# A change to a kernel

A Trainium2 kernel in raw Bass. Each change is traced through the code before it is run; then its result is given, and at the end why.

## The inputs

From the reference program:

~~~python
kernel_name = 'mk_prb_d1_jaxref_r4_88d2cc'
~~~

The reference program's inputs, by name, type and shape:

~~~text
L0_attn_x: float32 [16, 512, 256]
L0_attn_Wq: float32 [256, 256]
L0_attn_Wk: float32 [256, 256]
L0_attn_Wv: float32 [256, 256]
L0_attn_Wo: float32 [256, 256]
L0_attn_qn_w: float32 [16]
L0_attn_kn_w: float32 [16]
L0_ffn_centroids: float32 [8, 256]
L0_ffn_ln_g: float32 [256]
L0_ffn_ln_b: float32 [256]
L0_ffn_w1: float32 [8, 256, 1024]
L0_ffn_b1: float32 [8, 1024]
L0_ffn_w2: float32 [8, 1024, 256]
L0_ffn_b2: float32 [8, 256]
~~~

## The kernel

This version passes the check below. Parts that the changes do not touch are left out, as marked.

~~~python
import numpy as np
import concourse.bass as bass
from concourse import mybir
from contextlib import ExitStack
F32 = mybir.dt.float32
F32R = mybir.dt.float32r
BF16 = mybir.dt.bfloat16
I32 = mybir.dt.int32
U32 = mybir.dt.uint32
ALU = mybir.AluOpType
ACT = mybir.ActivationFunctionType
AX = mybir.AxisListType
B, N, D = 16, 512, 256
# ... lines 14 to 17 left out
P = 128
NT = T // P
CH = N // P
# ... lines 21 to 44 left out
XB = 3
# ... lines 46 to 81 left out
def scored(at):
    if at == 2 * (B - SCORE_FROM):
        return B - 1
    return SCORE_FROM + at // 2 if at in range(0, 2 * (B - 1 - SCORE_FROM), 2) else None
# ... lines 86 to 88 left out
def qk_at(nb, i):
    return PERIODS * (nb - 2) + 6 + i if i < 2 else PERIODS * (nb - 1) + i - 2
# ... lines 91 to 100 left out
def attention_and_routing(nc, a, out, k, ctx):
# ... lines 102 to 113 left out
    def sem(name):
        return ctx.enter_context(nc.semaphore(name))
# ... lines 116 to 130 left out
    xb = [sb(f"xb{i}", [P, CH, D]) for i in range(XB)]
    st = [sb(f"st{i}", [P, CH, 6]) for i in range(2)]
    mv = [sb(f"mv{i}", [P, CH, 2]) for i in range(2)]
    xshift = sb("xshift", [P, CH])
    veps = [sb(f"veps{i}", [P, CH]) for i in range(2)]
    rstd = [sb(f"rstd{i}", [P, CH]) for i in range(2)]
# ... lines 137 to 148 left out
    ssq = sb("ssq", [P, 64])
    lg = sb("lg", [P, 64])
    rs = [sb(f"rs{u}", [P, 64]) for u in range(2)]
    full = sb("full", [P, 2, N])
    hi = sb("hi", [P, 2, N], F32R)
    lo = sb("lo", [P, 2, N], F32R)
    stack = {n: [sb(f"st{n}{u}", [P, 4, N], F32R) for u in range(2)] for n in "qk"}
# ... lines 156 to 183 left out
    zero = sb("zero", [P, NT])
# ... lines 185 to 190 left out
    slot_div = sb("slot_div", [P, NT], I32)
    slot_p = sb("slot_p", [P, NT], BF16)
    slot_t = sb("slot_t", [P, NT], BF16)
    iota = sb("iota", [P, P])
    iota_h = sb("iota_h", [P, NT], BF16)
    S = [ps(f"S{i}", [P, 2, N]) for i in range(2)]
    pv = ps("pv", [P, N])
    W = [ps(f"W{i}", [P, N]) for i in range(2)]
    R = ps("R", [P, N])
    c_w = {n: sem(f"c_load_{n}") for n in "qkvo"}
# ... lines 201 to 208 stand in the diff
    s_proj, s_raw, s_sq, s_ssq, s_lg, s_rs, s_rk, s_rsq, s_rq, s_full, s_hi, s_lo = (
        sem(f"s_{n}") for n in ("proj", "raw", "sq", "ssq", "lg", "rs", "rk", "rsq", "rq", "full", "hi", "lo"))
    s_part = {(n, part): sem(f"s_part_{n}_{part}") for n in "qk" for part in ("hi", "lo")}
    s_stack = [sem(f"s_stack{u}") for u in range(2)]
    s_vp, s_v, s_qk, s_exp, s_pv, s_oT, s_rden, s_otok, s_on, s_onh, s_onl, s_wo, s_ao = (
        sem(f"s_{n}") for n in ("vp", "v", "qk", "exp", "pv", "oT", "rden", "otok", "on", "onh", "onl", "wo", "ao"))
    s_out = [sem(f"s_out{i}") for i in range(2)]
    g_mm, g_red, g_neg, g_turn, g_shf, g_shh, g_shl, g_out, g_in, g_zero = (
        sem(f"g_{n}") for n in ("mm", "red", "neg", "turn", "shf", "shh", "shl", "out", "in", "zero"))
    r_split, r_key, r_ge, r_pc, r_cnt, r_dg, r_best, r_ch, r_tie, r_sel, r_rank, r_place, r_last, r_iota, r_eq, r_hot, r_order, r_kept = (
        sem(f"r_{n}") for n in ("split", "key", "ge", "pc", "cnt", "dg", "best", "ch", "tie", "sel", "rank", "place", "last",
                                "iota", "eq", "hot", "order", "kept"))
    land = {n: xT[6 + i][:, 0, :].rearrange("p (d f) -> p d f", d=KD) for i, n in enumerate("qkvo")}
    offb = onf[:, 0:KD * P].rearrange("p (d f) -> p d f", d=KD)
    hot_p, hot_t = ([xT[8 + i // 2][:, i % 2, :].bitcast(BF16) if j == 0 else xT[6 + i // 2][:, i % 2, :].bitcast(BF16)
                     for i in range(HOT)] for j in range(2))
    hot_p, hot_t = ([h.rearrange("p (t q s) -> p t q s", t=COLS // 2, s=2) for h in hs] for hs in (hot_p, hot_t))
    hot_e = [xb[0][:, i, :].bitcast(BF16).rearrange("p (t q s) -> p t q s", t=COLS // 2, s=2) for i in range(2)]
    iota_r = xb[0][:, 2, 0:P].bitcast(BF16).rearrange("p (q s) -> p q s", s=2)
    word, part = (xb[2][:, 2, NT * i:NT * (i + 1)].bitcast(I32) for i in range(2))
    low = xb[2][:, 0:2, :].rearrange("p c d -> p (c d)").rearrange("p (e t) -> p e t", e=E)
    high_key, low_key = R[:, 5 * NT:6 * NT], R[:, 6 * NT:7 * NT]
    best, rank = R[:, NT - 1:NT], R[:, 7 * NT:8 * NT]
# ... lines 232 to 238 stand in the diff
        e.dma_start(xb[m % XB][:, :, :], x_batch[m]).then_inc(s_x[m % XB], 16)
    def load_first_x(e, half):
        at = slice(2 * half, 2 * half + 2)
        e.dma_start(xb[0][:, at, :], x_batch[0][:, at, :]).then_inc((s_x[0], c_x0)[half], 16)
    def put_part(e, nb, u, n, part):
        i = "qk".index(n)
        done = 2 * (2 * nb + u) + (1 if n == "k" else 2)
        e.wait_ge(s_hi if part == "hi" else s_lo, done)
        if nb and part == "hi" and n == "k":
            e.wait_ge(s_stack[u], 96 * nb)
        e.dma_start(parts_dram[u, i, ("hi", "lo").index(part)],
                    (hi if part == "hi" else lo)[:, i, :].bitcast(F32)).then_inc(s_part[n, part], 16)
    def put_parts(e, nb, u):
        for n in "kq":
            put_part(e, nb, u, n, "hi")
            put_part(e, nb, u, n, "lo")
    def stack_rows(e, u, n, part, r, pairs=slice(0, 4), done=None):
        src = parts_dram[u, "qk".index(n), part].rearrange("(p e) n -> e p n", e=2 * DH)
        e.dma_start(stack[n][u][r:P:4, pairs, :].bitcast(F32), src[:, pairs, :]).then_inc(done or s_stack[u], 16)
    def get_stack(e, nb, u):
        if nb:
            e.wait_ge(s_qk, HS * (nb - 1) + 16 * u + 16)
        elif u:
            e.wait_ge(c_blank, 1)
        half = 16 * (2 * nb + u + 1)
        e.wait_ge(s_part["k", "hi"], half)
        stack_rows(e, u, "k", 0, 0)
        stack_rows(e, u, "k", 0, 2)
        e.wait_ge(s_part["k", "lo"], half)
        stack_rows(e, u, "k", 1, 1)
        e.wait_ge(s_part["q", "hi"], half)
        stack_rows(e, u, "q", 0, 0)
# ... lines 271 to 292 stand in the diff
        put_part(e, 0, 0, "q", "lo")
        e.wait_ge(s_part["k", "hi"], 16)
        e.wait_ge(s_part["k", "lo"], 16)
        e.wait_ge(s_part["q", "hi"], 16)
        e.wait_ge(s_part["q", "lo"], 16)
        stack_rows(e, 0, "k", 0, 0, then)
        stack_rows(e, 0, "k", 0, 2, then)
        stack_rows(e, 0, "k", 1, 1, then)
        stack_rows(e, 0, "q", 0, 0, then)
        stack_rows(e, 0, "q", 0, 1, then)
        stack_rows(e, 0, "q", 1, 2, then)
    def shift_sync(e, n, u):
        at = [(i, h, 64 * h + 4 * i + 3) for i in range(2) for h in range(2)]
        src = [shift_dram[i].rearrange("(p e c) q -> e p (c q)", e=2, c=CH) for i in range(2)]
        e.dma_start(shift_dram.rearrange("i r (a b) -> (i r a) b", b=NT), zero[:, :]).then_inc(g_zero, 16)
        e.wait_ge(g_zero, 80 * n + 16)
        for i, h, row in at:
            e.dma_start(stack["q"][u][row:row + 1, :, :].bitcast(F32), src[i][h:h + 1]).then_inc(g_zero, 16)
# ... lines 311 to 315 left out
        for i, h, row in at:
            e.dma_start(stack["q"][u][row:row + 1, :, :].bitcast(F32), src[i][h:h + 1]).then_inc(g_in, 16)
        e.wait_ge(g_in, 64 * (n + 1))
    def sync_program(e, x):
# ... lines 320 to 326 left out
        for dst, src in ((tokens[:, :], a["tokens"]), (cand[:, :, :], a["cand"]), (iota[:, :], a["iota"])):
            e.dma_start(dst, src).then_inc(c_table, 16)
# ... lines 329 to 332 left out
        for b in range(B):
            nb = b + 1
            with e.If(needed > 0):
                shift_sync(e, 2 * b, 0)
            put_parts(e, b, 1)
            get_stack(e, b, 1)
            with e.If(needed > 0):
                shift_sync(e, 2 * b + 1, 1)
            if nb < B:
                put_parts(e, nb, 0)
                get_stack(e, nb, 0)
            if b == B - 2:
# ... lines 345 to 350 stand in the diff
            e.wait_ge(s_sT, m)
        to = S[m][:, d, :] if m < 2 else R[:, :]
        for c in range(CH):
            ins = e.transpose(to[:, c * P:(c + 1) * P], xb[m % XB][:, c, d * P:(d + 1) * P], k["ident"][:, :])
        ins.then_inc(s_turn, 1)
    def score_x(e, m):
        e.wait_ge(s_xT, 2 * m + 2)
        if m == 0:
            e.wait_ge(c_gain, 2)
        elif m == 1:
# ... lines 361 to 367 left out
    def project_qk(e, nb, i):
        u, n = i // 2, "qk"[i % 2]
        e.wait_ge(s_xl, 1 if nb == 0 else 2 * nb + 2)
        if i >= 2:
            e.wait_ge(s_raw, 4 * nb + turn_of(nb, i) - 1)
        elif nb >= 3:
            e.wait_ge(s_ao, 2 * (nb - 3) + i + 1)
        elif nb:
            e.wait_ge(s_v, 2 * (nb - 1) + turn_of(nb - 1, i) + 1)
        for j in range(6):
            d, (pw, px) = j // 3, PRODUCTS[j % 3]
            if nb == 0 and j == 3:
                e.wait_ge(s_xl, 2)
            ins = e.matmul(W[i % 2][:, :], w[n][pw][:, d, u * P:(u + 1) * P], (xh, xl)[px][nb % 2][:, d, :],
                           start=(j == 0), stop=(j == 5))
        ins.then_inc(s_proj, 1)
# ... lines 384 to 402 left out
        for c in range(2):
            at = (2 * i + c) * P
            for j in range(6):
                u, (px, pw) = j // 3, PRODUCTS[j % 3]
                ins = e.matmul(W[i][:, c * D:(c + 1) * D], (onh, onl)[px][:, u, at:at + P], w["o"][pw][:, u, :],
                               start=(j == 0), stop=(j == 5))
        ins.then_inc(s_wo, 1)
    def heads(e, b, hs):
        n = HS * b + hs
# ... lines 412 to 419 stand in the diff
        if n >= 2:
            e.wait_ge(s_exp, n - 1)
        for h in range(2):
            ins = e.matmul(S[n % 2][:, h, :], stack["k"][u][64 * h:64 * h + 64, p, c * P:(c + 1) * P],
                           stack["q"][u][64 * h:64 * h + 64, p, :], start=True, stop=True)
        ins.then_inc(s_qk, 1)
    def weigh(e, t):
        b, u, g, c = t // 16, t // 8 % 2, t // 4 % 2, t % 4
        e.wait_ge(s_exp, 2 * t + 2)
# ... lines 429 to 432 left out
        if t == 0:
            e.wait_ge(c_ocs, 1)
# ... lines 435 to 438 left out
    def shift_tensor(e, n, u):
        e.wait_ge(g_zero, 80 * (n + 1))
        for i in range(16):
# ... lines 442 to 444 left out
            for h in range(2):
                ins = e.matmul(S[i % 2][:, h, :], stack["q"][u][64 * h:64 * h + 64, p, c * P:(c + 1) * P],
                               stack["k"][u][64 * h:64 * h + 64, p, :], start=True, stop=True)
# ... lines 448 to 452 left out
    def route_tensor(e, ex, i):
# ... lines 454 to 463 left out
        elif i < STEPS:
# ... lines 465 to 477 left out
    def tensor_program(e, x):
# ... lines 479 to 481 left out
        for i in (1, 0, 3, 2):
            e.wait_ge(c_hi, 2 - i % 2)
            e.wait_ge(c_lo, 2 - i % 2)
            project_qk(e, 0, i)
# ... lines 486 to 491 left out
        project_v(e, 0, 0)
        score_x(e, 0)
        e.wait_ge(c_offb, 1)
        e.wait_ge(c_pv, 1)
        for d in range(KD):
            ins = e.matmul(pv[:, 0:E], offb[:, d, :], cent[:, d, :], start=(d == 0), stop=(d == KD - 1))
        ins.then_inc(c_oc, 1)
        e.wait_ge(c_below, 3)
        e.wait_ge(c_pool, 1)
# ... lines 501 to 508 stand in the diff
                at = PERIODS * b + kk
                if kk % 4 == 0:
# ... lines 511 to 525 stand in the diff
                    heads(e, b, 4 * kk + 1)
                    heads(e, b, 4 * kk + 2)
                if at:
                    weigh(e, 2 * at - 1)
                if scored(at - 3) is not None:
                    score_x(e, scored(at - 3))
                if at == PERIODS * B - 2:
                    x["turn"](e, 0, 0)
                    x["turn"](e, 0, 1)
                if not lean:
                    heads(e, b, 4 * kk + 2)
                heads(e, b, 4 * kk + 3)
                for m in (nb, nb + 1):
                    for i in range(4):
                        if m < B and qk_at(m, i) == at:
                            project_qk(e, m, i)
# ... lines 542 to 550 left out
                if scored(at - 1) is not None:
                    turn_x(e, scored(at - 1), 0)
                if scored(at - 2) is not None:
                    turn_x(e, scored(at - 2), 1)
# ... lines 555 to 577 left out
    def blank_stack(e):
        e.wait_ge(c_zero, 1)
        e.activation(stack["q"][1][:, :, :], zero[:, 0:1].unsqueeze(2).broadcast_to([P, 4, N]),
                     ACT.Copy).then_inc(c_blank, 1)
    def later_square(e, n):
        e.wait_ge(s_raw, 4 - n)
        e.wait_ge(c_ssq if n else s_ssq, 1)
        e.activation(sq[:, n, :], raw[1][:, n, :], ACT.Square).then_inc(s_sq, 1)
    def second_norm(e, cs):
        for c in cs:
            if c == 0:
                e.wait_ge(c_shift, 2)
                e.wait_ge(s_x[1], 16)
# ... lines 591 to 596 stand in the diff
            e.activation(xT[m][:, d, :], S[m][:, d, :], ACT.Copy).then_inc(s_xT, 1)
    def first_square(e, n):
        e.wait_ge(s_raw, 2 - n)
        e.activation(sq[:, n, :], raw[0][:, n, :], ACT.Square).then_inc(s_sq, 1)
    def first_inverse_rms(e, n):
        at = slice(32 * n, 32 * n + 32)
        summed, logs, done = (c_ssq, c_lg, c_rs) if n else (s_ssq, s_lg, s_rs)
        e.wait_ge(summed, 1)
        e.activation(lg[:, at], ssq[:, at], ACT.Ln, bias=eps_rms[:, 0:1], scale=1.0 / DH).then_inc(logs, 1)
        e.wait_ge(logs, 1)
        e.activation(rs[0][:, at], lg[:, at], ACT.Exp, scale=-0.5).then_inc(done, 1)
    def first_round(e, n):
        e.wait_ge(s_full, 2 - n)
        e.wait_ge(c_col, 1)
        e.activation(hi[:, n, :], full[:, n, :], ACT.Copy, scale=1.0 if n else wq_col[:, 0:1]).then_inc(s_hi, 1)
    def inverse_rms(e, nb, u):
        n = 2 * nb + u
        e.wait_ge(s_ssq, n + 1)
        if n:
            e.wait_ge(s_rs, n)
        e.activation(lg[:, :], ssq[:, :], ACT.Ln, bias=eps_rms[:, 0:1], scale=1.0 / DH).then_inc(s_lg, 1)
        e.wait_ge(s_lg, n + 1)
        if nb:
            e.wait_ge(s_rq, n - 1)
        e.activation(rs[u][:, :], lg[:, :], ACT.Exp, scale=-0.5).then_inc(s_rs, 1)
# ... lines 622 to 634 left out
    def scalar_program(e, x):
# ... lines 636 to 644 left out
        keep_first(e, 0)
        e.wait_ge(c_w["o"], 16)
        e.activation(w["o"][0][:, :, :], land["o"], ACT.Copy).then_inc(c_hi, 1)
        load_x(e, 3)
        first_square(e, 1)
        second_norm(e, (0, 1))
        first_inverse_rms(e, 1)
        second_norm(e, (2,))
        first_square(e, 0)
        second_norm(e, (3,))
        first_inverse_rms(e, 0)
        first_round(e, 1)
        round_first(e, 1)
# ... lines 658 to 669 stand in the diff
                at = PERIODS * b + kk
                if scored(at - 2) is not None:
                    evict_xT(e, scored(at - 2), 0)
                if scored(at - 3) is not None:
                    evict_xT(e, scored(at - 3), 1)
                    if scored(at - 3) + XB < B:
# ... lines 676 to 683 stand in the diff
                if at == 0:
                    load_x(e, 4)
# ... lines 686 to 691 stand in the diff
        x["first_gelus"](e)
        for i in range(2):
            evict_o(e, B - 1, i)
            put_out(e, B - 1, i)
    def moments(e, m):
# ... lines 697 to 702 stand in the diff
            ins = e.bn_stats(st[m % 2][:, c, :], xb[m % XB][:, c, :])
        ins.then_inc(s_bn, 1)
        e.wait_ge(s_bn, m + 1)
        for c in range(CH):
            ins = e.bn_aggr(mv[m % 2][:, c, :], st[m % 2][:, c, :])
        ins.then_inc(s_mv, 1)
        e.wait_ge(s_mv, m + 1)
        if m >= 2:
            e.wait_ge(s_rstd, m - 1)
# ... lines 712 to 718 stand in the diff
    def second_variance(e, m):
        i, n = m % 2, 3 * m
        if m >= 2:
            e.wait_ge(s_rstd2, m - 1)
        e.tensor_tensor(var2[i][:, :], rstd[i][:, :], rstd[i][:, :], ALU.mult).then_inc(s_v2, 1)
        e.wait_ge(s_v2, n + 1)
        e.tensor_tensor(var2[i][:, :], var2[i][:, :], mv[i][:, :, 1], ALU.mult).then_inc(s_v2, 1)
        e.wait_ge(s_v2, n + 2)
        e.tensor_scalar(var2[i][:, :], var2[i][:, :], LN_EPS, None, ALU.add).then_inc(s_v2, 1)
    def split_first(e, m):
        for d in range(KD):
            e.wait_ge(c_xh[m], d + 1)
            e.tensor_tensor(xl[m][:, d, :], S[m][:, d, :], xh[m][:, d, :].bitcast(F32), ALU.subtract).then_inc(s_xl, 1)
# ... lines 732 to 734 left out
    def first_sums(e, n):
        e.wait_ge(s_sq, 2 - n)
        e.tensor_reduce(ssq[:, 32 * n:32 * n + 32], sq[:, n, :].rearrange("p (r d) -> p r d", d=DH), AX.X,
                        ALU.add).then_inc(c_ssq if n else s_ssq, 1)
    def first_rest(e, n):
        e.wait_ge(s_hi, 2 - n)
        e.scalar_tensor_tensor(lo[:, n, :], full[:, n, :], 1.0 if n else wq_col[:, 0:1], hi[:, n, :].bitcast(F32),
                               ALU.mult, ALU.subtract).then_inc(s_lo, 1)
    def keep_score(e, m):
        e.wait_ge(s_sc, m + 1)
        if m:
            e.wait_ge(s_sm, m)
        e.transpose(sT[:, :, :].rearrange("p c e -> p (c e)"), R[:, 0:P]).then_inc(s_sT, 1)
        e.wait_ge(s_sT, m + 1)
        e.wait_ge(s_rstd2, m + 1)
        if m:
            e.wait_ge(s_score, m)
        e.tensor_tensor(sm[:, :, :], sT[:, :, 0:E], rstd2[m % 2][:, :].unsqueeze(2).broadcast_to([P, CH, E]),
                        ALU.mult).then_inc(s_sm, 1)
        e.wait_ge(s_sm, m + 1)
        e.tensor_tensor(scores[:, :, CH * m:CH * (m + 1)].rearrange("p e c -> p c e"), sm[:, :, :],
                        oc[:, :].unsqueeze(1).broadcast_to([P, CH, E]), ALU.add).then_inc(s_score, 1)
    def turn_raw(e, nb, i):
        u, n = i // 2, i % 2
        e.wait_ge(s_proj, 4 * nb + turn_of(nb, i) + 1)
        if nb:
            e.wait_ge(s_full, 2 * (2 * (nb - 1) + u) + 2)
        e.transpose(raw[u][:, n, :], W[n][:, :]).then_inc(s_raw, 1)
    def sum_squares(e, nb, u):
        n = 2 * nb + u
        e.wait_ge(s_sq, 2 * n + 2)
        if n:
            e.wait_ge(s_lg, n)
        e.tensor_reduce(ssq[:, :], sq[:, :, :].rearrange("p n (r d) -> p (n r) d", d=DH), AX.X, ALU.add).then_inc(s_ssq, 1)
    def turn_back(e, nb, u, n):
        done = 2 * nb + u
        if n == "k":
            e.wait_ge(s_rk, done + 1)
        else:
            e.wait_ge(s_rq, done + 1)
        if done:
            e.wait_ge(s_lo, 2 * (done - 1) + (1 if n == "k" else 2))
        i = "qk".index(n)
        e.transpose(full[:, i, :], raw[u][:, i, :]).then_inc(s_full, 1)
# ... lines 779 to 798 left out
    def shift_vector(e, n):
# ... lines 800 to 804 left out
        e.tensor_scalar(mx[:, :, :, :], mx[:, :, :, :], -1.0, None, ALU.mult).then_inc(g_neg, 1)
# ... lines 806 to 811 left out
    def split_scores(e, ex, j):
        bits, words, parts = word, scores[:, ex, :].bitcast(I32), part
# ... lines 814 to 819 left out
        elif j == 1:
            e.wait_ge(r_split, 6 * ex + 1)
            e.tensor_tensor(bits, bits, words, ALU.bitwise_xor).then_inc(r_split, 1)
        elif j == 2:
            e.wait_ge(r_split, 6 * ex + 2)
            e.tensor_scalar(parts, bits, LOW_BITS, None, ALU.arith_shift_right).then_inc(r_split, 1)
        elif j == 3:
            e.wait_ge(r_split, 6 * ex + 3)
            e.tensor_scalar(scores[:, ex, :], parts, UNIT, None, ALU.mult).then_inc(r_split, 1)
# ... lines 829 to 832 left out
    def ask(e, ex, i):
        n = STEPS * ex + i
        if i == 0:
# ... lines 836 to 838 left out
            e.scalar_tensor_tensor(high_key, taken[:, :], TAKEN, scores[:, ex, :], ALU.mult, ALU.add).then_inc(r_key, 1)
            e.memset(best[:, :], START).then_inc(r_key, 1)
            e.wait_ge(r_key, 4 * ex + 2)
        elif i == HIGH_STEPS:
# ... lines 843 to 854 left out
    def answer(e, ex, i):
# ... lines 856 to 859 left out
        e.scalar_tensor_tensor(best[:, :], digit[:, :], STEP[i], best[:, :], ALU.mult, ALU.add).then_inc(r_best, 1)
# ... lines 861 to 867 left out
    def choose_ties(e, ex):
        e.wait_ge(r_tie, ex + 1)
        e.tensor_scalar(need[:, :], R[:, 0:1], -1.0, float(C), ALU.mult, ALU.add).then_inc(r_place, 1)
        e.tensor_tensor_scan(csum[:, 1:1 + NT], R[:, 2 * NT:3 * NT], zero[:, :], 0.0, ALU.add, ALU.add).then_inc(r_place, 1)
# ... lines 872 to 874 left out
        e.scalar_tensor_tensor(tie[:, :], rank[:, :], need[:, 0:1], eq[:, :], ALU.is_lt, ALU.mult).then_inc(r_place, 1)
# ... lines 876 to 879 left out
    def place(e, ex):
# ... lines 881 to 885 left out
        e.tensor_tensor_scan(csum[:, 1:1 + NT], R[:, 2 * NT:3 * NT], zero[:, :], 0.0, ALU.add, ALU.add).then_inc(r_place, 1)
# ... lines 887 to 889 left out
        e.scalar_tensor_tensor(rank[:, :], rank[:, :], float(C * ex), sel[:, :], ALU.add, ALU.mult).then_inc(r_place, 1)
        e.wait_ge(r_place, n + 3)
        e.tensor_tensor(slot[:, :], slot[:, :], rank[:, :], ALU.add).then_inc(r_place, 1)
    def rest(e):
        e.wait_ge(r_sel, 2 * (E - 1))
        e.tensor_scalar(sel_last[:, :], taken[:, :], -1.0, 1.0, ALU.mult, ALU.add).then_inc(r_last, 1)
    def place_rest(e):
        e.wait_ge(r_rank, E)
        e.wait_ge(r_place, 8 * (E - 1))
        e.tensor_tensor_scan(csum[:, 1:1 + NT], R[:, 4 * NT:5 * NT], zero[:, :], 0.0, ALU.add, ALU.add).then_inc(r_last, 1)
# ... lines 900 to 902 left out
        e.scalar_tensor_tensor(rank_last[:, :], rank_last[:, :], float(C * (E - 1)), sel_last[:, :], ALU.add, ALU.mult).then_inc(r_last, 1)
# ... lines 904 to 912 left out
    def order_columns(e, i):
# ... lines 914 to 927 left out
        e.tensor_scalar(hot_t[i % HOT][:, :, 0:NT, :], hot_e[i % 2], tokens[:, 0:1], None, ALU.mult)
        e.tensor_tensor(hot_t[i % HOT][:, :, NT:2 * NT, :], hot_e[i % 2], pair(iota_h, NT), ALU.mult).then_inc(r_hot, 1)
    def keep_order(e):
# ... lines 931 to 933 left out
        e.scalar_tensor_tensor(k["order_rows"][:, :], R[:, NT:2 * NT], float(P), slot[:, :], ALU.mult, ALU.add).then_inc(r_kept, 1)
    def vector_program(e, x):
        e.memset(stack["q"][0][:, :, :].bitcast(F32), 0.0).then_inc(c_dve, 1)
# ... lines 937 to 939 left out
        e.memset(zero[:, :], 0.0).then_inc(c_zero, 1)
        e.memset(centg[:, :, :], 0.0).then_inc(c_gain, 1)
        moments(e, 0)
# ... lines 943 to 946 left out
        e.scalar_tensor_tensor(wq_row[:, :], qk_row[:, 0, :], SCALE, qk_row[:, 1, :], ALU.mult, ALU.mult).then_inc(c_wq, 1)
        e.scalar_tensor_tensor(wq_col[:, :], qk_col[:, 0:1], SCALE, qk_col[:, 1:2], ALU.mult, ALU.mult).then_inc(c_col, 1)
        e.wait_ge(c_gain, 1)
        e.tensor_tensor(centg[:, :, 0:E], cent[:, :, :], k["gain"][:, :].unsqueeze(2).broadcast_to([P, KD, E]),
                        ALU.mult).then_inc(c_gain, 1)
# ... lines 952 to 954 left out
        e.wait_ge(c_flag, 1)
        e.tensor_scalar(flag[:, :], flag_f[:, :], SAFE_BOUND / DH, None, ALU.is_gt).then_inc(c_flag, 1)
        split_first(e, 0)
        moments(e, 1)
        turn_raw(e, 0, 1)
        split_weights(e, "v")
        first_sums(e, 1)
        turn_raw(e, 0, 0)
        second_variance(e, 0)
# ... lines 964 to 983 stand in the diff
            nb = b + 1
            for kk in range(PERIODS):
                at = PERIODS * b + kk
                if kk % 4 == 0:
# ... lines 988 to 997 stand in the diff
                    e.wait_ge(c_table, 16 * TABLES)
                    e.memset(taken, 0.0)
                    for j in range(5):
                        split_scores(e, 0, j)
                if ex is not None and i == 0 and ex:
                    choose_ties(e, ex - 1)
                if ex is not None and i == 1 and ex:
                    place(e, ex - 1)
                if ex is not None and ex < E - 1:
                    if i:
                        answer(e, ex, i - 1)
                    if i < STEPS:
                        ask(e, ex, i)
                    else:
                        choose(e, ex)
                if ex == E - 1 and i == 0:
                    rest(e)
                if ex == E - 1 and i == 1:
# ... lines 1016 to 1022 stand in the diff
                if scored(at - 1) is not None:
                    norm_x(e, scored(at - 1))
# ... lines 1025 to 1033 stand in the diff
                if b and kk == 1:
                    turn_o(e, b - 1, 1)
                if kk == 5:
                    turn_o(e, b, 0)
                if b and kk == 0:
                    denominators(e, b - 1, 3)
                if kk in (2, 4, 6):
                    denominators(e, b, kk // 2 - 1)
                for u in range(2):
                    if nb < B and back_at(nb, u) == at:
                        turn_back(e, nb, u, "k")
                        turn_back(e, nb, u, "q")
# ... lines 1046 to 1064 left out
                if nb == B and kk == 6:
                    for d in range(KD):
                        x["first_affine"](e, d)
                    for d in range(KD):
                        x["split_n"](e, 0, d)
                if nb == B and kk == 7:
                    x["first_scale"](e, 1)
        denominators(e, B - 1, 3)
        turn_o(e, B - 1, 1)
    def first_power(e, m):
# ... lines 1075 to 1085 stand in the diff
        if m >= 2:
            e.wait_ge(s_sm, m - 1)
        e.tensor_tensor(rstd2[m % 2][:, :], var2[m % 2][:, :], k["half"][:, 0:CH], ALU.pow).then_inc(s_rstd2, 1)
    def split_x(e, nb):
        src, i = xT[nb % XRING], nb % 2
        e.wait_ge(s_xT, 2 * nb + 2)
        if nb >= 2:
            e.wait_ge(s_vp, 2 * (nb - 1))
        e.tensor_copy(xh[i][:, :, :], src[:, :, :]).then_inc(s_xh, 1)
        e.wait_ge(s_xh, nb - 1)
        for d in range(KD):
            e.tensor_tensor(xl[i][:, d, :], src[:, d, :], xh[i][:, d, :].bitcast(F32), ALU.subtract).then_inc(s_xl, 1)
    def square(e, nb, i):
# ... lines 1099 to 1102 left out
        e.tensor_tensor(sq[:, n, :], raw[u][:, n, :], raw[u][:, n, :], ALU.mult).then_inc(s_sq, 1)
    def scale_qk(e, nb, u):
        n = 2 * nb + u
        q, kk = (raw[u][:, i, :].rearrange("p (r d) -> p r d", d=DH) for i in range(2))
        e.wait_ge(s_rs, n + 1)
        e.tensor_tensor(kk, kk, rs[u][:, 32:64].unsqueeze(2).broadcast_to([P, 32, DH]), ALU.mult).then_inc(s_rk, 1)
        e.tensor_tensor(q, q, rs[u][:, 0:32].unsqueeze(2).broadcast_to([P, 32, DH]), ALU.mult).then_inc(s_rsq, 1)
        e.wait_ge(s_rsq, n)
        e.tensor_tensor(q, q, wq_row[:, :].unsqueeze(1).broadcast_to([P, 32, DH]), ALU.mult).then_inc(s_rq, 1)
    def first_scale_qk(e):
        q, kk = (raw[0][:, i, :].rearrange("p (r d) -> p r d", d=DH) for i in range(2))
        e.wait_ge(c_rs, 1)
        e.tensor_tensor(kk, kk, rs[0][:, 32:64].unsqueeze(2).broadcast_to([P, 32, DH]), ALU.mult).then_inc(s_rk, 1)
        e.wait_ge(s_rs, 1)
        e.tensor_tensor(q, q, rs[0][:, 0:32].unsqueeze(2).broadcast_to([P, 32, DH]), ALU.mult).then_inc(s_rq, 1)
    def split_qk(e, nb, u):
        half = 2 * nb + u
        for i, n in ((1, "k"), (0, "q")):
            done = 2 * half + 2 - i
            e.wait_ge(s_full, done)
# ... lines 1123 to 1129 stand in the diff
                e.wait_ge(s_part[n, "lo"], 16 * half)
            e.tensor_tensor(lo[:, i, :], full[:, i, :], hi[:, i, :].bitcast(F32), ALU.subtract).then_inc(s_lo, 1)
    def divide(e, b, q):
        n, g = 4 * b + q, q % 2
        e.wait_ge(s_rden, n + 1)
        if n >= 2:
            e.wait_ge(s_on, n // 2)
        e.tensor_tensor(otok[:, :, DH * g:DH * (g + 1)], oT[n % 2][:, :, 0:DH],
                        rden[n % 2][:, :].unsqueeze(2).broadcast_to([P, 16, DH]), ALU.mult).then_inc(s_otok, 1)
    def split_o(e, b, u):
# ... lines 1140 to 1146 left out
    def gpsimd_program(e, x):
        e.memset(k["eps_ln"][:, :], LN_EPS)
        e.memset(k["half"][:, :], -0.5).then_inc(c_below, 1)
        for i in range(2):
            e.memset(v[i][:, :, :, :], 1.0)
            ins = e.memset(stack["k"][i][:, :, :].bitcast(F32), 1.0)
        ins.then_inc(c_pool, 1)
        e.wait_ge(c_below, 1)
        first_power(e, 0)
        e.wait_ge(s_xn, 1)
        e.memset(below[:, :], 1.0).then_inc(c_below, 1)
        e.wait_ge(c_below, 2)
# ... lines 1159 to 1184 stand in the diff
                for u in range(2):
                    if nb < B and squares_at(nb, u) + 1 == at:
                        scale_qk(e, nb, u)
                if nb < B and (back_at(nb, 0) + 1 == at):
                    split_qk(e, nb, 0)
                if nb == B and kk == 2:
                    for c in range(CH):
                        x["gather"](e, 0, c)
                if kk in (2, 4, 6):
# ... lines 1194 to 1203 left out
                if nb < B and back_at(nb, 1) == at:
                    split_qk(e, nb, 1)
# ... lines 1206 to 1210 left out
    tiles = dict(xT=xT, xb=xb, xh=xh, xl=xl, stack=stack, prob=prob, sq=sq, full=full, hi=hi, lo=lo,
# ... lines 1212 to 1220 left out
def experts(nc, a, out, k, ctx, t):
    U = 2
# ... lines 1223 to 1225 left out
    G = 4
    def sb(name, shape, dt=F32):
        return ctx.enter_context(nc.sbuf_tensor(name, shape, dt))
    def sem(name):
        return ctx.enter_context(nc.semaphore(name))
# ... lines 1231 to 1238 left out
    g = [flat(t["xb"][1]), flat(t["xb"][2]), flat(t["xT"][8]), flat(t["xT"][9])]
# ... lines 1240 to 1242 left out
    nT = [t["nT"], [t["hi"], t["lo"]]]
    act = [flat(x) for x in t["act"]]
    hid = [[[t["stack"][n][u][:, j, :] for n in "kq" for j in range(4)] for u in range(2)],
# ... lines 1246 to 1251 left out
    mv = [sb(f"e_mv{u}", [P, CH, 2]) for u in range(G)]
# ... lines 1253 to 1257 left out
    xshift = [sb(f"e_xs{u}", [P, CH]) for u in range(G)]
# ... lines 1259 to 1264 left out
    f_const, f_one = sem("f_const"), sem("f_one")
    f_w1, f_w2, f_w1h, f_w1l, f_w2h, f_w2l = (sem(f"f_{n}") for n in ("w1", "w2", "w1h", "w1l", "w2h", "w2l"))
    f_b2 = [sem(f"f_b2{i}") for i in range(2)]
    f_g = [sem(f"f_g{u}") for u in range(G)]
    f_bn, f_mv, f_std, f_zs, f_zv, f_turn, f_nf, f_nh, f_nl, f_base = (
        sem(f"f_{n}") for n in ("bn", "mv", "std", "zs", "zv", "turn", "nf", "nh", "nl", "base"))
    f_up, f_act, f_hh, f_hv, f_hl, f_dn, f_y = (sem(f"f_{n}") for n in ("up", "act", "hh", "hv", "hl", "dn", "y"))
    f_rest = sem("f_rest")
    f_out = [sem(f"f_out{u}") for u in range(2)]
# ... lines 1274 to 1323 left out
    def layer_up(e, n, fc):
# ... lines 1325 to 1330 left out
        elif j % 2 == 0:
# ... lines 1332 to 1337 left out
    def layer_down(e, n, c, fc):
        if fc == 0 and CH * n + c >= 2:
            e.wait_ge(f_y, CH * n + c - 1)
        elif fc == 0 and c == 0:
# ... lines 1342 to 1350 left out
        ins = e.matmul(down[c % 2][:, 0:D], hid[n % 2][1][fc][:, tokens], both[:, 0:D], start=False, stop=(fc == NFC - 1),
                       skip_group_check=True)
# ... lines 1353 to 1382 left out
    def scale_scalar(e, n):
# ... lines 1384 to 1387 left out
        for c in range(2):
            ins = e.activation(z[:, c, :], g[u][:, c, :], ACT.Identity, bias=zshift[u][:, c:c + 1], scale=inv[u][:, 1, c:c + 1])
        ins.then_inc(f_zs, 1)
    def affine(e, n, d):
# ... lines 1392 to 1394 left out
        e.activation(nf[:, d, :], turned(n, d)[:, :], ACT.Identity, bias=k["offset"][:, d:d + 1],
                     scale=k["gain"][:, d:d + 1]).then_inc(f_nf, 1)
    def gelu(e, n, fc):
# ... lines 1398 to 1401 left out
        e.activation(act[fc % UP], up[fc % UP], ACT.Gelu_apprx_tanh,
                     bias=b1[:, n // U, fc:fc + 1]).then_inc(f_act, 1)
        if fc % 2:
# ... lines 1405 to 1407 left out
            elif n:
# ... lines 1409 to 1438 left out
    def moments(e, n, c):
        if c == 0:
            e.wait_ge(f_g[n % G], 16 * CH * (n // G + 1))
            if n:
                e.wait_ge(f_mv, n)
        ins = e.bn_stats(st[:, c, :], g[n % G][:, c, :])
        if c == CH - 1:
            ins.then_inc(f_bn, 1)
    def aggregate(e, n):
# ... lines 1448 to 1450 left out
        for c in range(CH):
            ins = e.bn_aggr(mv[n % G][:, c, :], st[:, c, :])
        ins.then_inc(f_mv, 1)
    def first_scale(e, n):
# ... lines 1455 to 1457 left out
        for c in range(CH):
            ins = e.tensor_scalar(z[:, c, :], g[n][:, c, :], mv[n][:, c, 0:1], inv[n][:, 1, c:c + 1], ALU.subtract, ALU.mult)
# ... lines 1460 to 1462 left out
    def first_affine(e, d):
# ... lines 1464 to 1466 left out
        e.tensor_scalar(nf[:, d, :], turned(0, d)[:, :], k["gain"][:, d:d + 1], k["offset"][:, d:d + 1],
                        ALU.mult, ALU.add).then_inc(f_nf, 1)
# ... lines 1469 to 1474 left out
    def scale_vector(e, n):
# ... lines 1476 to 1479 left out
        for c in range(2, CH):
            ins = e.tensor_scalar(z[:, c, :], g[u][:, c, :], mv[u][:, c, 0:1], inv[u][:, 1, c:c + 1], ALU.subtract, ALU.mult)
        ins.then_inc(f_zv, 1)
    def add_x(e, n):
# ... lines 1484 to 1488 left out
        for c in range(CH):
            e.scalar_tensor_tensor(g[u][:, c, :], g[u][:, c, :], xscale[u][:, c:c + 1], b2[ex % 2],
                                   ALU.mult, ALU.add).then_inc(f_base, 1)
    def split_n(e, n, d):
# ... lines 1493 to 1496 left out
        elif n:
            for part in t["s_part"].values():
                e.wait_ge(part, 32 * B)
# ... lines 1500 to 1502 left out
    def split_hid(e, n, fc):
# ... lines 1504 to 1506 left out
        else:
# ... lines 1508 to 1510 left out
            elif n:
# ... lines 1512 to 1515 left out
    def finish(e, n, c):
# ... lines 1517 to 1522 left out
        e.scalar_tensor_tensor(y[u][:, c, :], down[c % 2][:, D:2 * D], xshift[n % G][:, c:c + 1], g[n % G][:, c, :],
# ... lines 1524 to 1526 left out
    def first_moments(e, n):
        for c in range(CH):
            moments(e, n, c)
        aggregate(e, n)
    def vector_program(e):
# ... lines 1532 to 1539 left out
        for n in range(UNITS):
            ex = n // U
            for fc in range(NFC):
# ... lines 1543 to 1546 left out
                if n and n + 2 < UNITS and 1 <= fc <= CH:
                    moments(e, n + 2, fc - 1)
# ... lines 1549 to 1564 left out
    def gather(e, n, c):
# ... lines 1566 to 1568 left out
        elif n == 0:
# ... lines 1570 to 1581 left out
    def scales(e, n):
# ... lines 1583 to 1592 left out
        e.tensor_tensor(va[u][:, 0, :], mv[u][:, :, 1], k["eps_ln"][:, :], ALU.add).then_inc(f_std, 1)
        e.wait_ge(f_std, i + 1)
        e.tensor_tensor(va[u][:, 1, :], va[u][:, 0, :], k["eps_ln"][:, :], ALU.mult).then_inc(f_std, 1)
        e.wait_ge(f_std, i + 2)
        e.tensor_tensor(va[u][:, 1, :], va[u][:, 1, :], mv[u][:, :, 1], ALU.add).then_inc(f_std, 1)
# ... lines 1598 to 1600 left out
        e.tensor_tensor(nm[u][:, :], mv[u][:, :, 0], minus[:, :], ALU.mult).then_inc(f_std, 1)
        e.wait_ge(f_std, i + 5)
        e.tensor_tensor(zshift[u][:, :], nm[u][:, :], inv[u][:, 1, :], ALU.mult).then_inc(f_std, 1)
        e.tensor_tensor(xscale[u][:, :], inv[u][:, 0, :], one[:, :], ALU.add)
        e.tensor_tensor(xshift[u][:, :], nm[u][:, :], inv[u][:, 0, :], ALU.mult).then_inc(f_std, 1)
# ... lines 1606 to 1619 left out
def kernel(**inputs):
# ... lines 1621 to 1626 left out
    arrays = {
# ... lines 1628 to 1631 left out
        "qk_row": np.broadcast_to(np.stack([i["L0_attn_qn_w"], i["L0_attn_kn_w"]])[None], (P, 2, DH)),
        "qk_col": np.tile(np.stack([i["L0_attn_qn_w"], i["L0_attn_kn_w"]], 1), (P // DH, 1)),
# ... lines 1634 to 1654 left out
~~~

## The check

Each version is built for the chip and then run in the instruction-level simulator with its race detector on. The run must end, and the outputs must be finite and agree with the reference within bounds. A version can fail by a data race, a semaphore race, a deadlock, NaN or inf, wrong values, a read of memory that it has not written, or a refusal by the build. The simulator fills memory that was never written with NaN and refuses most reads of bytes that still belong to an earlier tile.

## Change 1, to the kernel above

~~~diff
--- before.py
+++ after.py
@@ -201,8 +201,9 @@
     c_const, c_hi, c_lo, c_wq, c_flag, c_gain, c_offb, c_oc, c_ocs, c_dve, c_pool, c_below, c_pv = (
         sem(f"c_{n}") for n in ("const", "hi", "lo", "wq", "flag", "gain", "offb", "oc", "ocs", "dve", "pool", "below", "pv"))
     c_xh = [sem(f"c_xh{m}") for m in range(2)]
-    c_x0, c_ssq, c_lg, c_rs, c_col, c_stack, c_table, c_zero, c_blank, c_shift = (
-        sem(f"c_{n}") for n in ("x0", "ssq", "lg", "rs", "col", "stack", "table", "zero", "blank", "shift"))
+    c_x0, c_ssq, c_lg, c_rs, c_col, c_table, c_zero, c_blank, c_shift, s_xs = (
+        sem(f"c_{n}") for n in ("x0", "ssq", "lg", "rs", "col", "table", "zero", "blank", "shift", "xs"))
+    c_stack = [sem(f"c_stack{p}") for p in range(2)]
     s_x = [sem(f"s_x{i}") for i in range(XB)]
     s_bn, s_mv, s_ve, s_rstd, s_v2, s_rstd2, s_xn, s_turn, s_xT, s_sc, s_sT, s_sm, s_score, s_xh, s_xl = (
         sem(f"s_{n}") for n in ("bn", "mv", "ve", "rstd", "v2", "rstd2", "xn", "turn", "xT", "sc", "sT", "sm", "score", "xh", "xl"))
@@ -232,7 +233,8 @@
     tie, taken = R[:, 3 * NT:4 * NT], R[:, 4 * NT:5 * NT]
     CONSTS = 6
     TABLES = 3
-    FIRST_ROWS = 12
+    FIRST_ROWS = 6
+    SHARED = range(2, 6)
     def load_x(e, m):
         if m >= XB:
             e.wait_ge(s_turn, 2 * (m - XB) + 2)
@@ -271,22 +273,25 @@
         stack_rows(e, u, "q", 0, 1)
         e.wait_ge(s_part["q", "lo"], half)
         stack_rows(e, u, "q", 1, 2)
-    def first_rows(e, n, part, r):
+    def first_row(e, n, part, r, p):
         i = "qk".index(n)
-        for p in range(2):
-            e.dma_start(stack[n][0][r:P:4, p, :].bitcast(F32),
-                        (hi if part == "hi" else lo)[32 * p:32 * p + 32, i, :].bitcast(F32)).then_inc(c_stack, 16)
+        e.dma_start(stack[n][0][r:P:4, p, :].bitcast(F32),
+                    (hi if part == "hi" else lo)[32 * p:32 * p + 32, i, :].bitcast(F32)).then_inc(c_stack[p], 16)
     def first_stack(e):
         then = slice(2, 4)
         e.wait_ge(c_pool, 1)
         e.wait_ge(s_hi, 1)
-        first_rows(e, "k", "hi", 0)
-        first_rows(e, "k", "hi", 2)
+        first_row(e, "k", "hi", 0, 0)
+        first_row(e, "k", "hi", 2, 0)
+        first_row(e, "k", "hi", 0, 1)
         e.wait_ge(s_lo, 1)
-        first_rows(e, "k", "lo", 1)
+        first_row(e, "k", "lo", 1, 0)
         e.wait_ge(c_dve, 1)
         e.wait_ge(s_lo, 2)
-        first_rows(e, "q", "lo", 2)
+        first_row(e, "q", "lo", 2, 0)
+        first_row(e, "k", "hi", 2, 1)
+        first_row(e, "k", "lo", 1, 1)
+        first_row(e, "q", "lo", 2, 1)
         put_part(e, 0, 0, "k", "hi")
         put_part(e, 0, 0, "k", "lo")
         put_part(e, 0, 0, "q", "hi")
@@ -345,6 +350,8 @@
                 x["load_first"](e)
     def turn_x(e, m, d):
         e.wait_ge(s_xn, m + 1)
+        if m in SHARED:
+            e.wait_ge(s_xs, m - 1)
         if m >= 2 and d:
             e.wait_ge(s_xT, 2 * m + 1)
         elif m >= 2:
@@ -412,8 +419,9 @@
         u, g, c, i = hs // 16, hs // 8 % 2, hs // 2 % 4, hs % 2
         p = 2 * g + i
         if n == 0:
-            e.wait_ge(c_stack, 16 * FIRST_ROWS)
+            e.wait_ge(c_stack[0], 16 * FIRST_ROWS)
         elif n == 1:
+            e.wait_ge(c_stack[1], 16 * FIRST_ROWS)
             e.wait_ge(s_xT, 4)
         elif hs % 16 == 0 or n == 8:
             e.wait_ge(s_stack[u], 96 * (b + 1))
@@ -501,8 +509,6 @@
         e.wait_ge(c_dve, 1)
         e.wait_ge(c_flag, 2)
         needed = e.value_load(flag[0:1, 0:1], min_val=0, max_val=1)
-        project_qk(e, 1, 0)
-        project_qk(e, 1, 1)
         for b in range(B):
             nb = b + 1
             for kk in range(PERIODS):
@@ -511,15 +517,20 @@
                     with e.If(needed > 0):
                         u = kk // 4
                         e.wait_ge(s_stack[u], 96 * (b + 1))
-                        e.wait_ge(c_stack, 16 * FIRST_ROWS)
+                        for landed in c_stack:
+                            e.wait_ge(landed, 16 * FIRST_ROWS)
                         e.wait_ge(s_xT, 4)
                         if b or u:
                             e.wait_ge(s_exp, 4 * at)
                         shift_tensor(e, 2 * b + u, u)
                 lean = at >= PERIODS * (B - 1) - 2 and at not in (PERIODS * (B - 1) + 4, PERIODS * (B - 1) + 5)
                 heads(e, b, 4 * kk)
+                if at == 0:
+                    project_qk(e, 1, 0)
                 if not lean:
                     heads(e, b, 4 * kk + 1)
+                if at == 0:
+                    project_qk(e, 1, 1)
                 if at:
                     weigh(e, 2 * at - 2)
                 if lean:
@@ -591,6 +602,13 @@
             ins = e.activation(xb[1][:, c, :], xb[1][:, c, :], ACT.Identity, bias=xshift[:, c:c + 1], scale=rstd[1][:, c:c + 1])
         if c == CH - 1:
             ins.then_inc(s_xn, 1)
+    def later_norm(e, m, c):
+        e.wait_ge(c_shift, 2 * m)
+        e.wait_ge(s_x[m % XB], 16 * (m // XB + 1))
+        ins = e.activation(xb[m % XB][:, c, :], xb[m % XB][:, c, :], ACT.Identity, bias=xshift[:, c:c + 1],
+                           scale=rstd[m % 2][:, c:c + 1])
+        if c == CH - 1:
+            ins.then_inc(s_xs, 1)
     def keep_first(e, m):
         for d in range(KD):
             e.wait_ge(s_xl, 2 * m + d + 1)
@@ -658,12 +676,11 @@
         first_round(e, 0)
         e.wait_ge(c_dve, 1)
         e.wait_ge(s_hi, 2)
-        first_rows(e, "q", "hi", 0)
-        first_rows(e, "q", "hi", 1)
+        for p in range(2):
+            first_row(e, "q", "hi", 0, p)
+            first_row(e, "q", "hi", 1, p)
+        keep_first(e, 1)
         later_square(e, 1)
-        later_square(e, 0)
-        keep_first(e, 1)
-        inverse_rms(e, 0, 1)
         for b in range(B):
             nb = b + 1
             for kk in range(PERIODS):
@@ -676,8 +693,14 @@
                         load_x(e, scored(at - 3) + XB)
                 if b and kk in (5, 6):
                     evict_o(e, b - 1, kk - 5)
+                if scored(at - 1) in SHARED:
+                    later_norm(e, scored(at - 1), 2)
                 softmax(e, 4 * at)
+                if at == 0:
+                    later_square(e, 0)
                 softmax(e, 4 * at + 1)
+                if scored(at - 1) in SHARED:
+                    later_norm(e, scored(at - 1), 3)
                 for u in range(2):
                     if nb < B and squares_at(nb, u) + 1 == at:
                         inverse_rms(e, nb, u)
@@ -686,6 +709,8 @@
                 if b and kk == 5:
                     put_out(e, b - 1, 0)
                 softmax(e, 4 * at + 2)
+                if at == 0:
+                    inverse_rms(e, 0, 1)
                 softmax(e, 4 * at + 3)
                 if b and kk == 6:
                     put_out(e, b - 1, 1)
@@ -697,6 +722,8 @@
         e.wait_ge(s_x[m % XB], 16 * (m // XB + 1))
         if m >= 2:
             e.wait_ge(s_mv, m - 1)
+        if m - 2 in SHARED or m == 3:
+            e.wait_ge(c_shift, 2 * (m - 2))
         for c in range(CH):
             if m == 0 and c == 2:
                 e.wait_ge(c_x0, 16)
@@ -712,7 +739,7 @@
         e.tensor_scalar(veps[m % 2][:, :], mv[m % 2][:, :, 1], LN_EPS, None, ALU.add).then_inc(s_ve, 1)
     def norm_x(e, m):
         e.wait_ge(s_rstd, m + 1)
-        for c in range(CH):
+        for c in range(2 if m in SHARED else CH):
             ins = e.tensor_scalar(xb[m % XB][:, c, :], xb[m % XB][:, c, :], mv[m % 2][:, c, 0:1], rstd[m % 2][:, c:c + 1],
                                   ALU.subtract, ALU.mult)
         ins.then_inc(s_xn, 1)
@@ -964,20 +991,16 @@
         first_sums(e, 0)
         turn_back(e, 0, 0, "k")
         turn_raw(e, 0, 3)
+        first_rest(e, 1)
+        turn_back(e, 0, 0, "q")
         turn_raw(e, 0, 2)
-        turn_back(e, 0, 0, "q")
-        first_rest(e, 1)
         first_rest(e, 0)
+        split_first(e, 1)
         copy_v(e, 0, 1)
         copy_v(e, 0, 0)
-        split_first(e, 1)
-        sum_squares(e, 0, 1)
-        turn_raw(e, 1, 0)
         e.wait_ge(c_oc, 1)
         e.tensor_copy(oc[:, :], pv[:, 0:E]).then_inc(c_ocs, 1)
         second_variance(e, 1)
-        e.wait_ge(c_ocs, 1)
-        keep_score(e, 0)
         e.wait_ge(c_flag, 2)
         needed = e.value_load(flag[0:1, 0:1], min_val=0, max_val=1)
         for b in range(B):
@@ -988,10 +1011,12 @@
                     with e.If(needed > 0):
                         shift_vector(e, 2 * b + kk // 4)
                 if at == 0:
+                    e.wait_ge(c_ocs, 1)
+                    keep_score(e, 0)
+                    turn_raw(e, 1, 0)
+                    sum_squares(e, 0, 1)
+                    moments(e, 2)
                     turn_raw(e, 1, 1)
-                    turn_back(e, 0, 1, "k")
-                    moments(e, 2)
-                    turn_back(e, 0, 1, "q")
                     keep_score(e, 1)
                 ex, i = routed(at)
                 if at == ROUTE:
@@ -1016,7 +1041,7 @@
                     place_rest(e)
                 for m in (nb, nb + 1):
                     for i in range(4):
-                        if m < B and qk_at(m, i) + 1 == at and at:
+                        if m < B and qk_at(m, i) + 1 == at and at > 1:
                             turn_raw(e, m, i)
                 if scored(at) is not None and at:
                     moments(e, scored(at))
@@ -1025,9 +1050,14 @@
                     second_variance(e, scored(at - 1))
                 if scored(at - 3) is not None:
                     keep_score(e, scored(at - 3))
+                if at == 1:
+                    turn_back(e, 0, 1, "k")
                 for u in range(2):
                     if nb < B and squares_at(nb, u) == at:
                         sum_squares(e, nb, u)
+                if at == 1:
+                    turn_back(e, 0, 1, "q")
+                    turn_raw(e, 1, 2)
                 for i in range(2):
                     if nb < B and v_at(nb, i) + 1 == at:
                         copy_v(e, nb, i)
@@ -1075,11 +1105,17 @@
         e.wait_ge(s_ve, m + 1)
         if m >= 2:
             e.wait_ge(s_v2, 3 * (m - 1))
+        if m - 2 in SHARED:
+            e.wait_ge(s_xs, m - 3)
         e.tensor_tensor(rstd[m % 2][:, :], veps[m % 2][:, :], k["half"][:, 0:CH], ALU.pow).then_inc(s_rstd, 1)
-    def second_shift(e):
-        e.wait_ge(s_rstd, 2)
-        e.tensor_tensor(xshift[:, :], mv[1][:, :, 0], rstd[1][:, :], ALU.mult).then_inc(c_shift, 1)
-        e.wait_ge(c_shift, 1)
+    def shift_x(e, m):
+        e.wait_ge(s_rstd, m + 1)
+        if m == 2:
+            e.wait_ge(s_xn, 2)
+        elif m > 2:
+            e.wait_ge(s_xs, m - 2)
+        e.tensor_tensor(xshift[:, :], mv[m % 2][:, :, 0], rstd[m % 2][:, :], ALU.mult).then_inc(c_shift, 1)
+        e.wait_ge(c_shift, 2 * m - 1)
         e.tensor_scalar(xshift[:, :], xshift[:, :], -1.0, None, ALU.mult).then_inc(c_shift, 1)
     def second_power(e, m):
         e.wait_ge(s_v2, 3 * m + 3)
@@ -1123,7 +1159,8 @@
             if half:
                 e.wait_ge(s_part[n, "hi"], 16 * half)
             if half == 1 and n == "k":
-                e.wait_ge(c_stack, 16 * FIRST_ROWS)
+                for landed in c_stack:
+                    e.wait_ge(landed, 16 * FIRST_ROWS)
             e.tensor_copy(hi[:, i, :], full[:, i, :]).then_inc(s_hi, 1)
             e.wait_ge(s_hi, done)
             if half:
@@ -1159,26 +1196,30 @@
         e.affine_select(out=below[:, :], in_=below[:, :], compare_op=ALU.is_ge, fill=0.0,
                         base=-1, pattern=[[1, P]], channel_multiplier=-1).then_inc(c_below, 1)
         first_power(e, 1)
-        second_shift(e)
+        shift_x(e, 1)
         first_scale_qk(e)
         second_power(e, 0)
-        scale_qk(e, 0, 1)
         second_power(e, 1)
         square(e, 1, 0)
         first_power(e, 2)
-        split_qk(e, 0, 1)
+        shift_x(e, 2)
+        scale_qk(e, 0, 1)
         for b in range(B):
             nb = b + 1
             for kk in range(PERIODS):
                 at = PERIODS * b + kk
                 if scored(at) is not None and at:
                     first_power(e, scored(at))
+                    if scored(at) in SHARED:
+                        shift_x(e, scored(at))
                 if scored(at - 1) is not None:
                     second_power(e, scored(at - 1))
                 for m in (nb, nb + 1):
                     for i in range(4):
                         if m < B and qk_at(m, i) + 1 == at:
                             square(e, m, i)
+                if at == 0:
+                    split_qk(e, 0, 1)
                 if b and kk == 0:
                     divide(e, b - 1, 3)
                     split_o(e, b - 1, 0)
~~~

### Trace

1. The hunks, in order.
- Semaphores: `c_stack` becomes a pair; `s_xs` is new.
- `FIRST_ROWS` 12→6; `SHARED = range(2, 6)`.
- `first_row` moves one pair `p` of `stack[n][0]`; `first_stack` is reordered.
- `turn_x` waits `s_xs`; `heads` waits `c_stack[0]`, then `c_stack[1]`.
- Tensor: `project_qk(1,0)`, `(1,1)` move into at=0 (`W[0]`, `W[1]`).
- Scalar: `later_norm` on `xb`; `keep_first(1)`, `later_square` and `inverse_rms(0,1)` move.
- Vector: `moments` waits `c_shift`; `norm_x` does two chunks; start-up order changes; `turn_back(0,1)` moves to at=1, and `turn_raw(1,2)` now stands behind it there.
- Gpsimd: `first_power` waits `s_xs`; `shift_x` writes `xshift`; `scale_qk(0,1)` and `split_qk(0,1)` move.

2. Is 96 the exact count of each `c_stack[p]`? For p=0 sync sends k hi to rows 0 and 2, k lo to row 1, q lo to row 2: four. Scalar sends q hi to rows 0 and 1: two. 6·16 = 96. For p=1 the same six appear. Every wait is for the full 96, so no partial DMA count is trusted. The `k` rows follow `c_pool`, the `q` rows follow `c_dve`, hi and lo follow `s_hi`/`s_lo`. `heads` n=0 has p=0, and n=1 has p=1 and adds the second wait; later heads follow in tensor order. `split_qk(0,1)` waits for both before overwriting `hi`, and its `lo` write comes later on that engine. Closed.

3. `SCORE_FROM` is not printed. The special handling of `moments(e, 2)` and `first_power(e, 2)` at start, with `at` tested for the rest, fits 2: scored(0)=2, scored(2)=3, scored(4)=4, scored(6)=5. `PERIODS` fits 8 from `4 * kk` heads over a half of 16. Negative arguments give None, and None is not in the range.

4. Who orders `xshift`? `shift_x(1)` brings `c_shift` to 1, 2; m=2 to 3, 4; m=5 to 9, 10. The inner wait `2 * m - 1` is 1, 3, 5, 7, 9, so each gpsimd read-after-write has its completion wait. Scalar waits 2m. Overwrite for m=2 waits `s_xn` 2, which `second_norm` posts after its last chunk. Overwrite for m=3 waits `s_xs` 1, posted by chunk 3 of `later_norm(2)`; m=5 waits 3, posted by m=4. Exact.

5. Can `rstd` be overwritten early? `first_power(4)` writes `rstd[0]`, last read on Scalar by `later_norm(2)`: wait `s_xs` m-3 = 1. m=7 waits 4 = `later_norm(5)`. m=3 is covered because `shift_x(2)` waited `s_xn` 2 earlier on gpsimd. Vector's reads are covered by `s_v2` 3(m-1). Closed.

6. Can `mv` be overwritten under gpsimd's read? `moments(3)` waits `c_shift` 2, `moments(4)` 4, `moments(7)` 10. The second increment of each pair follows a wait on the first, so the multiply reading `mv` has ended. m=2 overwrites `mv[0]`, which no `shift_x` reads before.

7. `xb`: vector writes chunks 0 and 1, scalar chunks 2 and 3. Does scalar write while `bn_stats` reads? `c_shift` 2m follows `s_rstd`, which follows `s_ve` and the aggregated `s_mv`. `turn_x(2)` waits `s_xn` 3 and `s_xs` 1; the reload of that buffer waits `s_turn`. The in-place operands and [P,1] bias and scale match `second_norm`. Could vector's `norm_x(2)` raise `s_xn` before scalar's m=1? `split_first(1)` earlier on vector needs `c_xh[1]`, thus the turn of m=1, which waited `s_xn` 2. Ordered.

8. Start-up on vector. `first_rest(1)` waits `s_hi` 1, needing `first_round(1)` and `s_full` 1, already issued. `turn_back(0,0,"q")` waits `s_rq` 1, from `s_rs` 1, which scalar posts before `first_round(1)`. Then `turn_raw(0,2)` gives `s_raw` 4. Tensor lines 486 to 491 are left out, but `project_qk(0,2)` needs only `s_raw` 2. `first_rest(0)` needs `s_hi` 2, then `split_first(1)` gives `s_xl` 4; scalar's `keep_first(1)` waits on exactly that, after `first_round(0)`. No cycle is visible.

9. At=0 by hand. Tensor: head 0 needs `c_stack[0]`; `project_qk(1,0)` needs `s_xl` 4 and `s_v` 2, both before vector's loop. Head 1 needs `s_xT` 4, posted by scalar before its loop. `project_qk(1,1)` needs `s_v` 1. Heads 2 and 3 need `s_exp` 1 and 2. `project_qk(1,2)` needs `s_raw` 5.
Scalar: softmax 0, `later_square(0)` (`s_raw` 4), softmax 1, softmax 2, then `inverse_rms(0,1)` on `s_ssq` 2.
Vector: `keep_score(0)`, `turn_raw(1,0)` (`s_proj` 5), `sum_squares(0,1)` (`s_sq` 4), `moments(2)`, `turn_raw(1,1)` (`s_proj` 6), `keep_score(1)`. None waits on something later in this circle. The call of `score_x(1)` is left out; `keep_score(0)` precedes any head-dependent wait on vector, so a wait on its `s_sT` is met.

10. Does gpsimd close a cycle? `square(1,0)` has left-out waits; its data come from `turn_raw(1,0)`, and its `sq` becomes free after `sum_squares(0,1)`, both at=0 on vector. `first_power(2)` needs `moments(2)`; `shift_x(2)` follows. `scale_qk(0,1)` needs `s_rs` 2, posted after softmax 2. Loop at=0: `square(1,1)`, then `split_qk(0,1)` waits `s_full` 3 and 4.
Vector at=1: `norm_x(2)`, `second_variance(2)`, `turn_back(0,1,"k")` on `s_rk` 2, possibly `sum_squares(1,0)` on `s_sq` 6, `turn_back` q on `s_rq` 2, `turn_raw(1,2)`. The sixth square precedes `split_qk(0,1)` on gpsimd, so vector never waits behind the split.

11. Counts of `s_sq`: scalar gives 1 to 4, gpsimd 5 and 6. Whether 5 can replace 4 rests on the left-out `sq` wait of `square`; the diff does not alter that function and the sum still precedes it in dependence.

12. Is `turn_raw(1,2)` done once? `at > 1` removes it from the general loop at at=1, where qk_at(1,2)+1 = 1; the explicit call replaces it. It waits `s_full` 4, which is why it stands behind turn_back q. `turn_raw(1,3)` remains at at=2; `project_qk(1,3)` at at=1 needs `s_raw` 6, reached at at=0.

13. Later shared periods: scalar at=3 needs `c_shift` 6. Gpsimd at=2 provides it after vector's `moments(3)` at=2 and `s_xs` 1 from scalar at=1. Tensor's turn at=3 needs `s_xs` 2, posted after softmax 13, whose heads tensor issued earlier that period. At=7 repeats this with `c_shift` 10 and `s_xs` 4. Closed.

14. No fault stands. The riskiest access is gpsimd's rewrite of the single `xshift` under scalar's reads, closed by `e.wait_ge(s_xs, m - 2)`. The left-out waits in `square` and the tensor start-up keep some doubt, mostly a deadlock or a race. The forecast is a pass.

Verdict before the run: it passes the check (chance of passing: 83 in 100).

### Result

The version passed the check. It also gave the right result on a Trainium2 chip.

## Why change 1 passed

A near version deadlocked:

~~~text
DeadlockException: Deadlock detected!
simulate(): machine quiescent with 12 timeline(s) still parked — deadlock:
  Core 0: DVE waits for an instruction of its own.
  The program has branches, so an instruction said to be still to come may never run.
  Core 0: DVE is stuck at I-13757 (StreamTranspose, kernel.py:789): s_full (Sem158) is 2 and must be >= 4. DVE I-13769 (StreamTranspose, kernel.py:805) would add 1, but comes 7 instructions after this wait, on the same engine; 61 more instructions would add to it.
[cut]
~~~

From that version to this one:

~~~diff
--- before.py
+++ after.py
@@ -1042,5 +1042,5 @@
                 for m in (nb, nb + 1):
                     for i in range(4):
-                        if m < B and qk_at(m, i) + 1 == at and at:
+                        if m < B and qk_at(m, i) + 1 == at and at > 1:
                             turn_raw(e, m, i)
                 if scored(at) is not None and at:
@@ -1058,4 +1058,5 @@
                 if at == 1:
                     turn_back(e, 0, 1, "q")
+                    turn_raw(e, 1, 2)
                 for i in range(2):
                     if nb < B and v_at(nb, i) + 1 == at:
~~~

The easiest place to break is vector's order at `at == 1`. `turn_raw(e, 1, 2)` has u = 1, so it waits `s_full` 2·(2·0+1)+2 = 4. The start-up `turn_back(e, 0, 0, …)` pair brings `s_full` only to 2. The missing two come from `turn_back(e, 0, 1, "k")` and `"q"` on the same in-order queue.

The near version kept `and at:` in the general loop. There `qk_at(1, 2) + 1 == 1` with m = nb = 1, so the loop issued the transpose ahead of both `turn_back` calls. The message shows this: DVE stuck at a StreamTranspose, `s_full` is 2 and must be >= 4, and I-13769, on the same engine, comes 7 instructions after the wait. The call `turn_raw(1,2)` is inferred from these values, which match only that reading of the differing lines.

Here `and at > 1` drops that call, and `turn_raw(e, 1, 2)` stands after `turn_back(e, 0, 1, "q")`. For i = 3 the period is 2, when `s_full` has been raised to 4. For i = 1 the sum is 0, already excluded before and issued explicitly.

The rule comes from the code's wait count and the message; the Trainium skill states that the Vector queue is strict FIFO. Simulator and chip both ran this version correctly.

The trace in hindsight. The forecast was right. Step 12 decided it: it found the removed call, its replacement, the `s_full` 4 wait and the reason for the place. Step 10 is false in "so vector never waits behind the split": `turn_back(1, 0, "k")` has done = 2 and waits `s_lo` 3, which `split_qk(0,1)` posts; the `at == 1` calls wait only `s_lo` 1 and 2.

Steps 3, 9 and 10 rested on unprinted `SCORE_FROM`, `PERIODS`, `turn_of` and `squares_at`; steps 8, 9 and 11 also met left-out tensor lines, the `score_x(1)` call and waits of `square`. The simulator pass settles start-up deadlock and the checked races there; the correct chip result covers only that run.

To carry over. When a producer call is moved to a later period of one in-order engine, evaluate the general loop's condition at that period and recount the semaphore that each call now ahead of the producer waits on.
